# A change to a kernel

A Trainium2 kernel in raw Bass. Each change is traced through the code before it is run; then its result is given, and at the end why.

## The inputs

The reference program's inputs, by name, type and shape:

~~~text
L0_attn_x: float32 [32, 256, 128]
L0_attn_W_in: float32 [512, 128]
L0_attn_conv_w: float32 [256, 1, 4]
L0_attn_conv_b: float32 [256]
L0_attn_W_x: float32 [288, 256]
L0_attn_W_dt: float32 [256, 256]
L0_attn_b_dt: float32 [256]
L0_attn_A_log: float32 [256, 16]
L0_attn_D: float32 [256]
L0_attn_W_out: float32 [128, 256]
L0_ffn_w_gate: float32 [128, 8]
L0_ffn_w1: float32 [8, 128, 256]
L0_ffn_w3: float32 [8, 128, 256]
L0_ffn_w2: float32 [8, 256, 128]
~~~

## The kernel

This version passes the check below. Parts that the changes do not touch are left out, as marked.

~~~python
import concourse.bass as bass
from concourse import mybir
from contextlib import ExitStack
F32 = mybir.dt.float32
F32R = mybir.dt.float32r
I32 = mybir.dt.int32
U32 = mybir.dt.uint32
ALU = mybir.AluOpType
ACT = mybir.ActivationFunctionType
AX_X = mybir.AxisListType.X
P = 128
BATCH, SEQ, D = 32, 256, 128
TOKENS = BATCH * SEQ
TILES = TOKENS // P
GROUP = 512
GROUPS = TOKENS // GROUP
GT = GROUP // P
SPG = GROUP // SEQ
INNER, STATE, TAPS = 256, 16, 4
HALVES = INNER // P
EXPERTS, HID, TOP_K = 8, 256, 2
SLOTS = 512
PAIRS = TOKENS * TOP_K
MOE_TILES = (PAIRS + EXPERTS * (SLOTS - 1)) // SLOTS
EPS = 1e-5
QUARTERS = 4
FILLED = 16 * 2 * GT
QT = TILES // QUARTERS
ROW = D + EXPERTS
STEPS_A = 3
EXP_CAP = 40.0
SLOT3 = 3
REGION = TOKENS + SLOTS
CHUNKS = ((0, 1), (1, 2), (3, 1))
SETUP_AT = (5, 7, 9)
GATHERS = (7, 0, 6, 5, 1, 2, 3, 4)
EARLY = (5, 6, 7)
STORES = (0, 1, 5, 2, 6, 3, 7, 4)
ADDS_LAST = 2 * min(EARLY) + 2
CHAIN = 7
def block_kernel(nc, x, W_in, conv_w, conv_b, W_x, W_dt, b_dt, A_log, D_skip, W_out,
                 w_gate, w1, w3, w2, out):
    xs_dram = nc.dram_tensor("moe_in", (EXPERTS * REGION, ROW), F32, kind="Internal").ap()
    ys_dram = nc.dram_tensor("moe_out", (MOE_TILES * SLOTS, D), F32, kind="Internal").ap()
    ctx = ExitStack()
    with ctx:
        def sb(name, shape, dt=F32):
            return ctx.enter_context(nc.sbuf_tensor(name, shape, dt))
        def pb(name):
            return ctx.enter_context(nc.psum_tensor(name, [P, 2 * GROUP], F32))
        def sem(name):
            return ctx.enter_context(nc.semaphore(name))
        xacc = sb("xacc", [P, TILES, D])
        xnT = sb("xnT", [P, TOKENS])
        xn = sb("xn", [P, TILES * ROW])
        xn_row = xn[:, :].rearrange("p (t r) -> p t r", r=ROW)
# ... lines 57 to 67 left out
        slot_u = sb("slot_u", [P, TOP_K, TILES], U32)
        eid_i = sb("eid_i", [P, MOE_TILES], I32)
        src_i = sb("src_i", [P, MOE_TILES], I32)
        back_u = sb("back_u", [P, TOP_K, TILES], U32)
        pad_i = sb("pad_i", [P, EXPERTS], I32)
        nbdt = sb("nbdt", [P, HALVES])
        bdt05 = sb("bdt05", [P, HALVES])
        chosen = sb("chosen", [P, TOP_K, TILES, EXPERTS])
        sf = sb("sf", [P, TOP_K, TILES])
        move_row = sb("move_row", [P, EXPERTS])
        zrow = sb("zrow", [P, 1, ROW])
        tile_oh = sb("tile_oh", [P, MOE_TILES, EXPERTS])
        slot_pe = sb("slot_pe", [P, GT, EXPERTS])
        slot_p = sb("slot_p", [P, 2, GT])
        acc = sb("acc", [P, HALVES, GROUP])
        xc = sb("xc", [P, SLOT3, HALVES, GROUP])
# ... lines 84 to 92 left out
        whi = sb("whi", [P, 2, 2 * HID], F32R)
        wlo = sb("wlo", [P, 2, 2 * HID], F32R)
        xhi = sb("xhi", [P, 2, SLOTS], F32R)
        xlo = sb("xlo", [P, 2, SLOTS], F32R)
        def in_xn(at, n):
            return xn[:, at:at + n]
        w13 = [in_xn(512 * b, 512) for b in range(2)]
        w2b = [in_xn(1024 + 256 * b, 256) for b in range(2)]
        xs = [in_xn(1536 + GT * ROW * b, GT * ROW).rearrange("p (j r) -> p j r", j=GT) for b in range(2)]
        sil = in_xn(2624, 1024)
        hid = [in_xn(3648 + 1024 * b, 1024) for b in range(2)]
        yo = [in_xn(5696 + 512 * b, 512) for b in range(2)]
        def flat(t):
            return t.rearrange("p a b -> p (a b)")
        win_raw = flat(acc[:, :, :])[:, 0:512].rearrange("p (a b) -> p a b", a=4)
# ... lines 108 to 116 left out
        iot = flat(al[:, :, :])[:, 256:640].bitcast(I32)
        ones64 = flat(al[:, :, :])[:, 640:704]
        thr = flat(al[:, :, :])[:, 704:832].rearrange("p (e m) -> p e m", e=EXPERTS)
        rev = flat(al[:, :, :])[:, 832:840]
        tix = flat(al[:, :, :])[:, 840:840 + MOE_TILES]
        nte = flat(al[:, :, :])[:, 896:904]
        nti = flat(al[:, :, :])[:, 904:912]
        reg0 = flat(al[:, :, :])[:, 912:920]
        eid_f = flat(al[:, :, :])[:, 920:920 + MOE_TILES]
        row_f = flat(al[:, :, :])[:, 960:960 + MOE_TILES]
# ... lines 127 to 136 left out
        L = je(hbuf[:, 0, :])
        L2 = je(hbuf[:, 1, :])
        oh1, oh2 = chosen[:, 0], chosen[:, 1]
        msk = je(y2[:, 0, :])
        tmp = je(y2[:, 1, :])
        tot = je(sz[:, 2, 0, :])
        inc = je(sz[:, 2, 1, :])
        m1 = gbuf[:, 1, 0:64]
        m2 = gbuf[:, 1, 64:128]
        c1 = gbuf[:, 1, 128:192]
        dlt = gbuf[:, 1, 320:384]
        den = gbuf[:, 1, 384:448]
        prob = flat(xc[:, 2, :, :])[:, 936:936 + 64]
        cmp_m = flat(xc[:, 2, :, :])[:, 0:EXPERTS * 16].rearrange("p (e m) -> p e m", e=EXPERTS)
        cmp_t = flat(xc[:, 2, :, :])[:, 128:128 + MOE_TILES * EXPERTS].rearrange("p (t e) -> p t e", e=EXPERTS)
        cmp_s = flat(xc[:, 2, :, :])[:, 512:512 + MOE_TILES * EXPERTS].rearrange("p (t e) -> p t e", e=EXPERTS)
        tail = flat(xc[:, 2, :, :])[:, 896:896 + MOE_TILES]
        PA, PB, PC, PD = pb("PA"), pb("PB"), pb("PC"), pb("PD")
# ... lines 155 to 158 left out
        s_zrow = sem("s_zrow")
        s_fill = sem("s_fill")
        s_cst = sem("s_cst")
# ... lines 162 to 175 left out
        s_slot = sem("s_slot")
        s_eid = sem("s_eid")
        s_tab = sem("s_tab")
        s_back = sem("s_back")
        s_scat = sem("s_scat")
        s_xp = sem("s_xp")
        s_z = sem("s_z")
# ... lines 183 to 200 left out
        s_w13 = [sem(f"s_w13_{b}") for b in range(2)]
        s_w2 = [sem(f"s_w2_{b}") for b in range(2)]
        s_xs = [sem(f"s_xs_{b}") for b in range(2)]
        s_ys = [sem(f"s_ys_{b}") for b in range(2)]
        s_whi = sem("s_whi")
        s_wlo = sem("s_wlo")
        s_T = sem("s_T")
# ... lines 208 to 210 left out
        s_h3 = sem("s_h3")
        s_sil = sem("s_sil")
        s_hid = sem("s_hid")
        s_y = sem("s_y")
        s_yc = sem("s_yc")
        s_pe = sem("s_pe")
        s_ps = sem("s_ps")
        s_got = [sem(f"s_got_{k}") for k in range(GROUPS // 2)]
        s_store = sem("s_store")
        x_q = x.rearrange("b l d -> (b l) d").rearrange("(q j p) d -> q p j d", q=QUARTERS, p=P)
        out_t = out.rearrange("b l d -> (b l) d").rearrange("(j p) d -> p j d", p=P)
        ys_tile = ys_dram.rearrange("(t j p) d -> p t j d", p=P, j=GT)
        ctx.enter_context(nc.allow_non_contiguous_dma(reason="three vectors of 256 elements"))
        block = ctx.enter_context(nc.Block())
        def mixer(eng, step, first, last):
            def whole(g):
                step(g, g % SLOT3, g + 1 < GROUPS, 0 <= g < GROUPS, 1 <= g <= GROUPS, g >= 2)
            start = max(first, 2)
            for g in range(first, min(start, last)):
                whole(g)
            turns = max(min(last, GROUPS - 1) - start, 0) // SLOT3
            if turns:
                with eng.Fori(0, turns) as i:
                    for k in range(SLOT3):
                        step(i * SLOT3 + (start + k), (start + k) % SLOT3, True, True, True, True)
            for g in range(start + turns * SLOT3, last):
                whole(g)
        @block.sync
        def _(sp):
# ... lines 240 to 260 left out
            def load_up(t, b, first):
                e = entry(eid_i, t, EXPERTS - 1)
                row = entry(src_i, t, EXPERTS * REGION - SLOTS)
                if not first:
                    sp.wait_ge(s_whi, t - 1)
                    sp.wait_ge(s_wlo, t - 1)
                dst = w13[b].rearrange("p (a h) -> p a h", a=2)
                sp.dma_start(dst[:, 0, :], w1[bass.ds(e, 1)].rearrange("e d h -> d (e h)")).then_inc(s_w13[b], 16)
                sp.dma_start(dst[:, 1, :], w3[bass.ds(e, 1)].rearrange("e d h -> d (e h)")).then_inc(s_w13[b], 16)
                if not first:
                    sp.wait_ge(s_T, t - 1)
                    sp.wait_ge(s_pe, t - 1)
                sp.dma_start(xs[b],
                             xs_dram[bass.ds(row, SLOTS), :].rearrange("(j p) d -> p j d", p=P)).then_inc(s_xs[b], 16)
            def load_down(t, b, first):
                e = entry(eid_i, t, EXPERTS - 1)
                if not first:
                    sp.wait_ge(s_y, t - 1)
                sp.dma_start(w2b[b].rearrange("p (o k d) -> p o k d", o=1, k=HALVES),
                             w2[bass.ds(e, 1)].rearrange("e (k p) d -> p e k d", p=P)).then_inc(s_w2[b], 16)
            def store(t, b):
                sp.wait_ge(s_yc, t + 1)
                dst = ys_tile[:, t:t + 1] if isinstance(t, int) else ys_tile[:, bass.ds(t, 1)]
                sp.dma_start(dst, yo[b].rearrange("p (o j d) -> p o j d", o=1, j=GT)).then_inc(s_ys[b], 16)
            sp.wait_ge(s_eid, 1)
            sp.wait_ge(s_zrow, 1)
            for e in range(EXPERTS):
                row = entry(pad_i, e, EXPERTS * REGION - SLOTS)
                sp.dma_start(xs_dram[bass.ds(row, SLOTS), :].rearrange("(j p) d -> p j d", p=P),
                             zrow[:, :, :].broadcast_to([P, GT, ROW])).then_inc(s_fill, 16)
            sp.wait_ge(s_fill, 16 * EXPERTS)
            sp.wait_ge(s_scat, 16 * TOP_K * TILES)
            load_up(0, 0, True)
            load_down(0, 0, True)
# ... lines 295 to 297 left out
            load_up(3, 1, False)
            with sp.Fori(0, (MOE_TILES - 5) // 2) as i:
                load_down(i * 2 + 2, 0, False)
                store(i * 2, 0)
                load_up(i * 2 + 4, 0, False)
                load_down(i * 2 + 3, 1, False)
                store(i * 2 + 1, 1)
                load_up(i * 2 + 5, 1, False)
            t = MOE_TILES - 3
            load_down(t, 0, False)
            store(t - 2, 0)
            load_up(t + 2, 0, False)
            load_down(t + 1, 1, False)
            store(t - 1, 1)
            load_down(t + 2, 0, False)
            for t in range(MOE_TILES - 3, MOE_TILES):
                store(t, t % 2)
            for k in STORES:
                sp.wait_ge(s_add, 2 * k + 3)
                sp.wait_ge(s_got[k], FILLED * TOP_K)
                at = slice(2 * k * GT, (2 * k + 2) * GT)
                sp.dma_start(out_t[:, at], xacc[:, at]).then_inc(s_store, 16)
            sp.wait_ge(s_store, 16 * (GROUPS // 2))
        @block.gpsimd
        def _(gp):
            gp.memset(ident[:, :], 0.0).then_inc(s_cst, 1)
            gp.memset(tri, 0.0).then_inc(s_cst, 1)
            gp.memset(ones_pp, 1.0).then_inc(s_cst, 1)
            gp.memset(inv16, 1.0 / STATE).then_inc(s_cst, 1)
            gp.memset(ones64, 1.0).then_inc(s_cst, 1)
            gp.iota(iot[:, 0:128], [[0, EXPERTS], [SLOTS, 16]], base=0, channel_multiplier=0).then_inc(s_cst, 1)
            gp.iota(iot[:, 128:128 + EXPERTS], [[-1, EXPERTS]], base=EXPERTS, channel_multiplier=0).then_inc(s_cst, 1)
            gp.iota(iot[:, 256:256 + MOE_TILES], [[1, MOE_TILES]], base=0, channel_multiplier=0).then_inc(s_cst, 1)
            gp.iota(iot[:, 320:320 + EXPERTS], [[REGION, EXPERTS]], base=0, channel_multiplier=0).then_inc(s_cst, 1)
            gp.wait_ge(s_cst, 9)
            gp.affine_select(out=ident[:, :], in_=ident[:, :], compare_op=ALU.not_equal, fill=1.0,
                             base=0, pattern=[[-1, P]], channel_multiplier=1).then_inc(s_cst, 1)
            gp.affine_select(out=tri, in_=tri, compare_op=ALU.is_ge, fill=1.0,
                             base=0, pattern=[[-1, P]], channel_multiplier=1).then_inc(s_cst, 1)
            for n, (q0, qn) in enumerate(CHUNKS):
                gp.wait_ge(s_slot, n + 1)
                for j in range(q0 * QT, (q0 + qn) * QT):
                    for k in range(TOP_K):
                        gp.indirect_dma_start(xs_dram, bass.IndirectOffsetOnAxis(ap=slot_u[:, k, j:j + 1], axis=0),
                                              xn_row[:, j, :], None).then_inc(s_scat, 16)
            def step(t, n, b, more):
                gp.wait_ge(s_whi, t + 1)
                if not (isinstance(t, int) and t < 2):
                    gp.wait_ge(s_h3, t - 1)
                gp.tensor_tensor(wlo[:, b, :], w13[b], whi[:, b, :].bitcast(F32), ALU.subtract).then_inc(s_wlo, 1)
            step(0, 0, 0, True)
            step(1, 0, 1, True)
            with gp.Fori(0, (MOE_TILES - 3) // 2) as i:
                step(i * 2 + 2, i + 1, 0, True)
                step(i * 2 + 3, i + 1, 1, True)
            step(MOE_TILES - 1, 0, 0, False)
            gp.wait_ge(s_back, TOP_K)
            gp.wait_ge(s_ys[0], 16 * ((MOE_TILES + 1) // 2))
            gp.wait_ge(s_ys[1], 16 * (MOE_TILES // 2))
            def gather(k, c):
                if c:
                    gp.wait_ge(s_got[k], FILLED)
                elif k not in EARLY:
                    gp.wait_ge(s_add, 2 * k + 3)
                for tile in range(2 * k * GT, 2 * (k + 1) * GT):
                    gp.indirect_dma_start(
                        xacc[:, tile, :], None, ys_dram,
                        bass.IndirectOffsetOnAxis(ap=back_u[:, c, tile:tile + 1], axis=0),
                        compute_op=ALU.add).then_inc(s_got[k], 16)
            for n, k in enumerate(GATHERS):
                gather(k, 0)
                if n:
                    gather(GATHERS[n - 1], 1)
            gather(GATHERS[-1], 1)
        @block.tensor
        def _(pe):
            def setup(r):
# ... lines 375 to 394 left out
                            last = pe.matmul(PB[:, ib * 256:(ib + 1) * 256], wx_raw[:, kb, ib * P:(ib + 1) * P],
                                             wdtT[:, kb, :], start=(kb == 0), stop=(kb == 1))
                last.then_inc(s_wtp, 1)
            pe.wait_ge(s_cst, 11)
            pe.wait_ge(s_wg, 16)
            def logits(g):
                pe.wait_ge(s_xnT, g + 1)
                q = g * GT // QT
                if q >= 2:
                    pe.wait_ge(s_lcp, q - 1)
                for j in range(GT * g, GT * g + GT):
                    at = (q + 1) % 2 * 512 + j * EXPERTS
                    last = pe.matmul(PC[:, at:at + EXPERTS], xnT[:, j * P:(j + 1) * P],
                                     wg[:, :], start=True, stop=True)
                last.then_inc(s_lg, 1)
# ... lines 410 to 552 left out
        def _(act):
# ... lines 554 to 570 left out
            def softmax_exp(n):
                q0, qn = CHUNKS[n]
                J = slice(q0 * QT, (q0 + qn) * QT)
# ... lines 574 to 681 left out
        def _(ve):
            count = [0]
            def link(ins):
                count[0] += 1
                ins.then_inc(s_dve, 1)
                ve.wait_ge(s_dve, count[0])
            ve.memset(zrow[:, :, :], 0.0).then_inc(s_zrow, 1)
            ve.sem_inc(s_add, 1)
            def statistics(q):
                ve.wait_ge(s_x[q] if q else s_x0, 16)
                for j in range(QT):
                    if q == 0 and j == QT // 2:
                        ve.wait_ge(s_x[q], 16)
                    last = ve.bn_stats(st[:, j, :], xacc[:, q * QT + j, :])
                link(last)
                for j in range(QT):
                    last = ve.bn_aggr(mv[:, j, :], st[:, j, :])
                link(last)
                ve.tensor_scalar(var, mv[:, :, 1], EPS, None, ALU.add).then_inc(s_var, 1)
                ve.wait_ge(s_var, q + 1)
                ve.wait_ge(s_std, q + 1)
                link(ve.reciprocal(rst, std))
                link(ve.tensor_tensor(nrt, rst, rst, ALU.mult))
                link(ve.tensor_tensor(nrt, nrt, var, ALU.mult))
                link(ve.tensor_scalar(nrt, nrt, -0.5, 1.5, ALU.mult, ALU.add))
                link(ve.tensor_tensor(rst, rst, nrt, ALU.mult))
# ... lines 708 to 715 left out
            def norm(q):
                statistics(q)
                scale(q)
            def pick(logit, best, oh, t_, c_, shape):
                rev_b = rev.unsqueeze(1).broadcast_to(shape)
                link(ve.reduce_max(best, logit, AX_X))
                link(ve.tensor_tensor(t_, logit, best.unsqueeze(2).broadcast_to(shape), ALU.is_equal))
                link(ve.tensor_tensor(t_, t_, rev_b, ALU.mult))
                link(ve.reduce_max(c_, t_, AX_X))
                link(ve.tensor_tensor(oh, rev_b, c_.unsqueeze(2).broadcast_to(shape), ALU.is_equal))
            def take_logits(q):
                ve.wait_ge(s_lg, (q + 1) * QT // GT)
                at, Q = (q + 1) % 2 * 512, slice(q * QT, (q + 1) * QT)
                ve.tensor_copy(L[:, Q, :], je(PC[:, at:at + 512])[:, Q, :]).then_inc(s_lcp, 1)
            def chunk(n):
                q0, qn = CHUNKS[n]
                return q0 * QT, qn * QT, slice(q0 * QT, (q0 + qn) * QT)
            def choose(n):
                j0, jn, J = chunk(n)
                shape = [P, jn, EXPERTS]
                ve.wait_ge(s_lcp, (j0 + jn) // QT)
                pick(L[:, J, :], m1[:, J], oh1[:, J, :], tmp[:, J, :], c1[:, J], shape)
                link(ve.scalar_tensor_tensor(L2[:, J, :], oh1[:, J, :], -3.0e38, L[:, J, :], ALU.mult, ALU.add))
                pick(L2[:, J, :], m2[:, J], oh2[:, J, :], tmp[:, J, :], c1[:, J], shape)
                ve.tensor_tensor(msk[:, J, :], oh1[:, J, :], oh2[:, J, :], ALU.add).then_inc(s_msk, 1)
                ve.tensor_tensor(dlt[:, J], m2[:, J], m1[:, J], ALU.subtract).then_inc(s_dlt, 1)
            def place(n):
                j0, jn, J = chunk(n)
# ... lines 744 to 755 left out
                    link(ve.reduce_sum(sf[:, k, J], L2[:, J, :], AX_X))
                ve.wait_ge(s_edl, n + 1)
                link(ve.tensor_scalar(c1[:, J], den[:, J], 1.0, None, ALU.add))
                link(ve.reciprocal(prob[:, J], c1[:, J]))
                link(ve.tensor_tensor(c1[:, J], prob[:, J], den[:, J], ALU.mult))
                link(ve.tensor_tensor(L2[:, J, :], oh1[:, J, :], prob[:, J].unsqueeze(2).broadcast_to(shape), ALU.mult))
                link(ve.tensor_tensor(tmp[:, J, :], oh2[:, J, :], c1[:, J].unsqueeze(2).broadcast_to(shape), ALU.mult))
                link(ve.tensor_tensor(xn_row[:, J, D:ROW], L2[:, J, :], tmp[:, J, :], ALU.add))
                ve.tensor_copy(slot_u[:, :, J], sf[:, :, J]).then_inc(s_slot, 1)
            def chain(g, slot, part):
                prv = (slot + 2) % SLOT3
                gates = thg[:, prv]
                def step(ins):
                    ins.then_inc(s_ch, 1)
                def after(n):
                    ve.wait_ge(s_ch, g * CHAIN - CHAIN + n)
                if part == 0:
                    ve.wait_ge(s_th, g)
                    step(ve.scalar_tensor_tensor(gbuf[:, :, :], th[:, :, :], -1.0, xc[:, prv], ALU.add, ALU.mult))
                    ve.wait_ge(s_al, g)
                    step(ve.tensor_scalar(al[:, :, :], al[:, :, :], 0.01, 0.99, ALU.max, ALU.min))
                elif part == 1:
                    after(2)
                    step(ve.memset(al[:, :, :].rearrange("p a (s l) -> p a s l", s=SPG)[:, :, :, 0], 0.0))
                    ve.wait_ge(s_thg, g)
                    step(ve.scalar_tensor_tensor(gbuf[:, :, :], gates[:, 0:1, :].broadcast_to([P, HALVES, GROUP]), 1.0,
                                                 gbuf[:, :, :], ALU.add, ALU.mult))
                elif part == 2:
                    after(4)
                    step(ve.tensor_tensor_scan(hbuf[:, :, :].rearrange("p a b -> p (a b)"),
                                               al[:, :, :].rearrange("p a b -> p (a b)"),
                                               gbuf[:, :, :].rearrange("p a b -> p (a b)"), 0.0, ALU.mult, ALU.add))
                elif part == 3:
                    after(5)
                    step(ve.scalar_tensor_tensor(ybuf[:, :, :], gates[:, 1:2, :].broadcast_to([P, HALVES, GROUP]), 1.0,
                                                 hbuf[:, :, :], ALU.add, ALU.mult))
                else:
                    after(6)
                    for c_ in range(HALVES):
                        last = ve.scalar_tensor_tensor(ybuf[:, c_, :], xc[:, prv, c_, :], dsk8[:, c_:c_ + 1],
                                                       ybuf[:, c_, :], ALU.mult, ALU.add)
                    step(last)
                    after(7)
                    ve.wait_ge(s_out, g)
                    ve.tensor_tensor(y2[:, :, :], ybuf[:, :, :], sz[:, prv], ALU.mult).then_inc(s_y2, 1)
            def softplus(g):
                ve.wait_ge(s_ln, g + 1)
                for c_ in range(HALVES):
                    last = ve.scalar_tensor_tensor(ebuf[:, c_, :], PC[:, c_ * GROUP:(c_ + 1) * GROUP],
                                                   nbdt[:, c_:c_ + 1], ebuf[:, c_, :], ALU.max, ALU.add)
                last.then_inc(s_dt, 1)
            def tap(g, j, c_):
                if c_ == 0:
                    if j == 1:
                        ve.wait_ge(s_tap0, g + 2)
                    else:
                        ve.wait_ge(s_cv, g * 2 + j + 1)
                a_v = acc[:, c_, :].rearrange("p (s l) -> p s l", s=SPG)[:, :, j:SEQ]
                p_v = PA[:, c_ * GROUP:(c_ + 1) * GROUP].rearrange("p (s l) -> p s l", s=SPG)
                ins = ve.scalar_tensor_tensor(a_v, p_v[:, :, 0:SEQ - j], cw[:, c_, TAPS - 1 - j:TAPS - j],
                                              a_v, ALU.mult, ALU.add)
                if c_ == HALVES - 1:
                    ins.then_inc(s_taps if j == TAPS - 1 else s_cv, 1)
            def add_out(g):
                static = isinstance(g, int)
                ve.wait_ge(s_out, g)
                if static and (g - 2) // 2 in EARLY:
                    ve.wait_ge(s_got[(g - 2) // 2], FILLED * TOP_K)
                at = bass.ds(g * GT - 2 * GT, GT) if not static else slice((g - 2) * GT, (g - 1) * GT)
                ve.tensor_tensor(xacc[:, at, :], PB[:, 0:GROUP].rearrange("p (j d) -> p j d", j=GT),
                                 xacc[:, at, :], ALU.add).then_inc(s_add, 1)
            def mix(g, slot, a, b, c, d):
                if a:
                    tap(g, 1, 0)
# ... lines 830 to 859 left out
                    tap(g, j, 1)
                softplus(g)
            norm(0)
            ve.wait_ge(s_cst, 11)
            ve.tensor_copy(thr, iot[:, 0:128].rearrange("p (e m) -> p e m", e=EXPERTS))
            ve.tensor_copy(rev, iot[:, 128:128 + EXPERTS])
            ve.tensor_copy(tix, iot[:, 256:256 + MOE_TILES])
            link(ve.tensor_copy(reg0, iot[:, 320:320 + EXPERTS]))
            norm(1)
            take_logits(0)
            choose(0)
# ... lines 871 to 893 left out
            link(ve.scalar_tensor_tensor(row_f, tix, float(SLOTS), row_f, ALU.mult, ALU.add))
            link(ve.tensor_scalar(tail, row_f, float(EXPERTS * REGION), None, ALU.is_lt))
            link(ve.tensor_tensor(row_f, row_f, tail, ALU.mult))
            link(ve.tensor_copy(src_i[:, :], row_f))
            link(ve.tensor_scalar(eid_f, eid_f, float(EXPERTS - 1), None, ALU.min))
            link(ve.tensor_tensor(pad_f, cnt, reg0, ALU.add))
            link(ve.tensor_copy(pad_i[:, :], pad_f))
            ve.tensor_copy(eid_i[:, :], eid_f).then_inc(s_eid, 1)
            link(ve.tensor_scalar(eid_f, eid_f, -1.0, float(EXPERTS), ALU.mult, ALU.add))
            link(ve.tensor_tensor(tile_oh[:, :, :], eid_f.unsqueeze(2).broadcast_to(te), rev.unsqueeze(1).broadcast_to(te),
                                  ALU.is_equal))
            move = move_row[:, :]
            link(ve.tensor_tensor(move, nti, nte, ALU.subtract))
            ve.scalar_tensor_tensor(move, move, float(SLOTS), reg0, ALU.mult, ALU.subtract).then_inc(s_tab, 1)
            mixer(ve, mix, 0, 1)
            ve.wait_ge(s_tab, 1)
            ve.wait_ge(s_slot, len(CHUNKS))
            ve.wait_ge(s_eid, 1)
            mixer(ve, mix, 1, STEPS_A - 1)
            mixer(ve, mix_before_experts, STEPS_A - 1, STEPS_A)
            def low(t, b, first):
                ve.wait_ge(s_xhi, t + 1)
                if not first:
                    ve.wait_ge(s_h3, t - 1)
                ve.tensor_tensor(xlo[:, b, :], PD[:, 0:512], xhi[:, b, :].bitcast(F32), ALU.subtract).then_inc(s_xlo, 1)
            def glu(t, b, first):
                ve.wait_ge(s_h3, t + 1)
                ve.wait_ge(s_sil, t + 1)
                if not first:
                    ve.wait_ge(s_y, t - 1)
                ve.tensor_tensor(hid[b], sil, PB[:, :], ALU.mult).then_inc(s_hid, 1)
            def own_p(t, n, b):
                ve.wait_ge(s_xs[b], n * 16 + 16)
                if not (isinstance(t, int) and t == 0):
                    ve.wait_ge(s_ps, t)
                at = slice(t, t + 1) if isinstance(t, int) else bass.ds(t, 1)
                ve.tensor_tensor(slot_pe[:, :, :], xs[b][:, :, D:ROW],
                                 tile_oh[:, at, :].broadcast_to([P, GT, EXPERTS]), ALU.mult).then_inc(s_pe, 1)
            def sum_p(t, b):
                ve.wait_ge(s_pe, t + 1)
                if not (isinstance(t, int) and t < 2):
                    ve.wait_ge(s_yc, t - 1)
                ve.reduce_sum(slot_p[:, b, :], slot_pe[:, :, :], AX_X).then_inc(s_ps, 1)
            def scale_y(t, n, b, first):
                ve.wait_ge(s_y, t + 1)
                ve.wait_ge(s_ps, t + 1)
                if not first:
                    ve.wait_ge(s_ys[b], n * 16)
                ve.tensor_tensor(yo[b].rearrange("p (j d) -> p j d", j=GT),
                                 PD[:, 512:1024].rearrange("p (j d) -> p j d", j=GT),
                                 slot_p[:, b, :].unsqueeze(2).broadcast_to([P, GT, D]), ALU.mult).then_inc(s_yc, 1)
            def tile_step_v(t, n, b, early=False, last=False):
                glu(t, b, early)
                if not last:
                    low(t + 1, 1 - b, early and t == 0)
                    own_p(t + 1, n + b, 1 - b)
                if not (early and t == 0):
                    scale_y(t - 1, n + b - 1, 1 - b, early or (isinstance(t, int) and t < 3))
                if not last:
                    sum_p(t + 1, 1 - b)
            def back(k):
                link(ve.tensor_tensor(L2, chosen[:, k], move.unsqueeze(1).broadcast_to([P, TILES, EXPERTS]), ALU.mult))
                link(ve.reduce_sum(c1, L2, AX_X))
                link(ve.tensor_tensor(sf[:, k, :], sf[:, k, :], c1, ALU.add))
                ve.tensor_copy(back_u[:, k, :], sf[:, k, :]).then_inc(s_back, 1)
            own_p(0, 0, 0)
            sum_p(0, 0)
            held = STEPS_A - 1
            low(0, 0, True)
            chain(held, held % SLOT3, 1)
            for t in range(2):
                tile_step_v(t, t // 2, t % 2, early=True)
                chain(held, held % SLOT3, 2 + t)
            tile_step_v(2, 1, 0)
            chain(held, held % SLOT3, 4)
            with ve.Fori(0, (MOE_TILES - 5) // 2) as i:
                tile_step_v(i * 2 + 3, i + 1, 1)
                tile_step_v(i * 2 + 4, i + 2, 0)
            back(0)
            tile_step_v(MOE_TILES - 2, (MOE_TILES - 2) // 2, 1)
            back(1)
            ve.wait_ge(s_back, TOP_K)
            tile_step_v(MOE_TILES - 1, (MOE_TILES - 1) // 2, 0, last=True)
            scale_y(MOE_TILES - 1, (MOE_TILES - 1) // 2, 0, False)
            mixer(ve, mix, STEPS_A, ADDS_LAST)
            for g in range(ADDS_LAST, GROUPS + 2):
                mix(g, g % SLOT3, g + 1 < GROUPS, g < GROUPS, g <= GROUPS, True)
_INS = ['L0_attn_x', 'L0_attn_W_in', 'L0_attn_conv_w', 'L0_attn_conv_b', 'L0_attn_W_x', 'L0_attn_W_dt',
        'L0_attn_b_dt', 'L0_attn_A_log', 'L0_attn_D', 'L0_attn_W_out', 'L0_ffn_w_gate', 'L0_ffn_w1',
        'L0_ffn_w3', 'L0_ffn_w2']
_OUTS = [((BATCH, SEQ, D), 'float32')]
def kernel(**inputs):
# ... lines 986 to 991 left out
    for name in _INS:
        a = _np.ascontiguousarray(inputs[name])
        arrays[f"in_{name}_dram"] = a
        args.append(nc.dram_tensor(f"in_{name}_dram", a.shape, _mybir.dt.from_np(a.dtype), kind="ExternalInput").ap())
    for i, (shape, dtype) in enumerate(_OUTS):
        dt = _mybir.dt.from_np(_np.dtype(dtype))
        args.append(nc.dram_tensor(f"out_{i}_dram", shape, dt, kind="ExternalOutput").ap())
# ... lines 999 to 1002 left out
~~~

## The check

Each version is built for the chip and then run in the instruction-level simulator with its race detector on. The run must end, and the outputs must be finite and agree with the reference within bounds. A version can fail by a data race, a semaphore race, a deadlock, NaN or inf, wrong values, a read of memory that it has not written, or a refusal by the build. The simulator fills memory that was never written with NaN and refuses most reads of bytes that still belong to an earlier tile.

## Change 1, to the kernel above

~~~diff
--- before.py
+++ after.py
@@ -26,22 +26,27 @@
 QUARTERS = 4
 FILLED = 16 * 2 * GT
 QT = TILES // QUARTERS
-ROW = D + EXPERTS
-STEPS_A = 3
+OWN, SHARE, HOME = D, D + 2, D + 4
+ROW = D + 5
+PAD_ROWS = P
+STEPS_A = 10
 EXP_CAP = 40.0
 SLOT3 = 3
 REGION = TOKENS + SLOTS
 CHUNKS = ((0, 1), (1, 2), (3, 1))
 SETUP_AT = (5, 7, 9)
-GATHERS = (7, 0, 6, 5, 1, 2, 3, 4)
+BLOCK = 2 * GT
+BLOCKS = TILES // BLOCK
+SUMS = (5, 6, 7, 0, 1, 2, 3, 4)
 EARLY = (5, 6, 7)
-STORES = (0, 1, 5, 2, 6, 3, 7, 4)
-ADDS_LAST = 2 * min(EARLY) + 2
+STORES = (0, 1, 2, 3, 4, 5, 6, 7)
+GOTS = 4
+OUTS = 4
 CHAIN = 7
 def block_kernel(nc, x, W_in, conv_w, conv_b, W_x, W_dt, b_dt, A_log, D_skip, W_out,
                  w_gate, w1, w3, w2, out):
     xs_dram = nc.dram_tensor("moe_in", (EXPERTS * REGION, ROW), F32, kind="Internal").ap()
-    ys_dram = nc.dram_tensor("moe_out", (MOE_TILES * SLOTS, D), F32, kind="Internal").ap()
+    yt_dram = nc.dram_tensor("moe_out", (PAIRS + PAD_ROWS, D), F32, kind="Internal").ap()
     ctx = ExitStack()
     with ctx:
         def sb(name, shape, dt=F32):
@@ -68,16 +73,16 @@
         slot_u = sb("slot_u", [P, TOP_K, TILES], U32)
         eid_i = sb("eid_i", [P, MOE_TILES], I32)
         src_i = sb("src_i", [P, MOE_TILES], I32)
-        back_u = sb("back_u", [P, TOP_K, TILES], U32)
+        dst_u = sb("dst_u", [P, MOE_TILES, GT], U32)
         pad_i = sb("pad_i", [P, EXPERTS], I32)
         nbdt = sb("nbdt", [P, HALVES])
         bdt05 = sb("bdt05", [P, HALVES])
         chosen = sb("chosen", [P, TOP_K, TILES, EXPERTS])
         sf = sb("sf", [P, TOP_K, TILES])
-        move_row = sb("move_row", [P, EXPERTS])
         zrow = sb("zrow", [P, 1, ROW])
-        tile_oh = sb("tile_oh", [P, MOE_TILES, EXPERTS])
-        slot_pe = sb("slot_pe", [P, GT, EXPERTS])
+        tile_r = sb("tile_r", [P, MOE_TILES])
+        mine = sb("mine", [P, GT, TOP_K])
+        part = sb("part", [P, GT, TOP_K])
         slot_p = sb("slot_p", [P, 2, GT])
         acc = sb("acc", [P, HALVES, GROUP])
         xc = sb("xc", [P, SLOT3, HALVES, GROUP])
@@ -99,9 +104,11 @@
         w13 = [in_xn(512 * b, 512) for b in range(2)]
         w2b = [in_xn(1024 + 256 * b, 256) for b in range(2)]
         xs = [in_xn(1536 + GT * ROW * b, GT * ROW).rearrange("p (j r) -> p j r", j=GT) for b in range(2)]
-        sil = in_xn(2624, 1024)
-        hid = [in_xn(3648 + 1024 * b, 1024) for b in range(2)]
-        yo = [in_xn(5696 + 512 * b, 512) for b in range(2)]
+        sil = in_xn(2600, 1024)
+        hid = [in_xn(3624 + 1024 * b, 1024) for b in range(2)]
+        yo = [in_xn(5672 + 512 * b, 512).rearrange("p (j d) -> p j d", j=GT) for b in range(OUTS)]
+        got = [in_xn(BLOCK * TOP_K * D * b, BLOCK * TOP_K * D).rearrange("p (j k d) -> p j k d", j=BLOCK, k=TOP_K)
+               for b in range(GOTS)]
         def flat(t):
             return t.rearrange("p a b -> p (a b)")
         win_raw = flat(acc[:, :, :])[:, 0:512].rearrange("p (a b) -> p a b", a=4)
@@ -146,7 +153,6 @@
         c1 = gbuf[:, 1, 128:192]
         dlt = gbuf[:, 1, 320:384]
         den = gbuf[:, 1, 384:448]
-        prob = flat(xc[:, 2, :, :])[:, 936:936 + 64]
         cmp_m = flat(xc[:, 2, :, :])[:, 0:EXPERTS * 16].rearrange("p (e m) -> p e m", e=EXPERTS)
         cmp_t = flat(xc[:, 2, :, :])[:, 128:128 + MOE_TILES * EXPERTS].rearrange("p (t e) -> p t e", e=EXPERTS)
         cmp_s = flat(xc[:, 2, :, :])[:, 512:512 + MOE_TILES * EXPERTS].rearrange("p (t e) -> p t e", e=EXPERTS)
@@ -176,7 +182,6 @@
         s_slot = sem("s_slot")
         s_eid = sem("s_eid")
         s_tab = sem("s_tab")
-        s_back = sem("s_back")
         s_scat = sem("s_scat")
         s_xp = sem("s_xp")
         s_z = sem("s_z")
@@ -201,7 +206,7 @@
         s_w13 = [sem(f"s_w13_{b}") for b in range(2)]
         s_w2 = [sem(f"s_w2_{b}") for b in range(2)]
         s_xs = [sem(f"s_xs_{b}") for b in range(2)]
-        s_ys = [sem(f"s_ys_{b}") for b in range(2)]
+        s_ys = [sem(f"s_ys_{b}") for b in range(OUTS)]
         s_whi = sem("s_whi")
         s_wlo = sem("s_wlo")
         s_T = sem("s_T")
@@ -213,13 +218,17 @@
         s_hid = sem("s_hid")
         s_y = sem("s_y")
         s_yc = sem("s_yc")
-        s_pe = sem("s_pe")
+        s_mine = sem("s_mine")
+        s_part = sem("s_part")
         s_ps = sem("s_ps")
-        s_got = [sem(f"s_got_{k}") for k in range(GROUPS // 2)]
+        s_dst = sem("s_dst")
+        s_half = sem("s_half")
+        s_full = sem("s_full")
+        s_got = [sem(f"s_got_{k}") for k in range(BLOCKS)]
         s_store = sem("s_store")
         x_q = x.rearrange("b l d -> (b l) d").rearrange("(q j p) d -> q p j d", q=QUARTERS, p=P)
         out_t = out.rearrange("b l d -> (b l) d").rearrange("(j p) d -> p j d", p=P)
-        ys_tile = ys_dram.rearrange("(t j p) d -> p t j d", p=P, j=GT)
+        yt_t = yt_dram[0:PAIRS, :].rearrange("(t p k) d -> p t k d", p=P, k=TOP_K)
         ctx.enter_context(nc.allow_non_contiguous_dma(reason="three vectors of 256 elements"))
         block = ctx.enter_context(nc.Block())
         def mixer(eng, step, first, last):
@@ -269,7 +278,8 @@
                 sp.dma_start(dst[:, 1, :], w3[bass.ds(e, 1)].rearrange("e d h -> d (e h)")).then_inc(s_w13[b], 16)
                 if not first:
                     sp.wait_ge(s_T, t - 1)
-                    sp.wait_ge(s_pe, t - 1)
+                    sp.wait_ge(s_part, t - 1)
+                    sp.wait_ge(s_dst, t - 1)
                 sp.dma_start(xs[b],
                              xs_dram[bass.ds(row, SLOTS), :].rearrange("(j p) d -> p j d", p=P)).then_inc(s_xs[b], 16)
             def load_down(t, b, first):
@@ -278,10 +288,6 @@
                     sp.wait_ge(s_y, t - 1)
                 sp.dma_start(w2b[b].rearrange("p (o k d) -> p o k d", o=1, k=HALVES),
                              w2[bass.ds(e, 1)].rearrange("e (k p) d -> p e k d", p=P)).then_inc(s_w2[b], 16)
-            def store(t, b):
-                sp.wait_ge(s_yc, t + 1)
-                dst = ys_tile[:, t:t + 1] if isinstance(t, int) else ys_tile[:, bass.ds(t, 1)]
-                sp.dma_start(dst, yo[b].rearrange("p (o j d) -> p o j d", o=1, j=GT)).then_inc(s_ys[b], 16)
             sp.wait_ge(s_eid, 1)
             sp.wait_ge(s_zrow, 1)
             for e in range(EXPERTS):
@@ -298,26 +304,29 @@
             load_up(3, 1, False)
             with sp.Fori(0, (MOE_TILES - 5) // 2) as i:
                 load_down(i * 2 + 2, 0, False)
-                store(i * 2, 0)
                 load_up(i * 2 + 4, 0, False)
                 load_down(i * 2 + 3, 1, False)
-                store(i * 2 + 1, 1)
                 load_up(i * 2 + 5, 1, False)
             t = MOE_TILES - 3
             load_down(t, 0, False)
-            store(t - 2, 0)
             load_up(t + 2, 0, False)
             load_down(t + 1, 1, False)
-            store(t - 1, 1)
             load_down(t + 2, 0, False)
-            for t in range(MOE_TILES - 3, MOE_TILES):
-                store(t, t % 2)
+            def fetch(n):
+                k = SUMS[n]
+                if n >= GOTS:
+                    sp.wait_ge(s_full, n - GOTS + 1)
+                sp.dma_start(got[n % GOTS], yt_t[:, k * BLOCK:(k + 1) * BLOCK]).then_inc(s_got[k], 16)
+            for b in range(OUTS):
+                sp.wait_ge(s_ys[b], 16 * GT * len(range(b, MOE_TILES, OUTS)))
+            for n in range(BLOCKS):
+                fetch(n)
             for k in STORES:
+                sp.wait_ge(s_full, SUMS.index(k) + 1)
                 sp.wait_ge(s_add, 2 * k + 3)
-                sp.wait_ge(s_got[k], FILLED * TOP_K)
-                at = slice(2 * k * GT, (2 * k + 2) * GT)
+                at = slice(k * BLOCK, (k + 1) * BLOCK)
                 sp.dma_start(out_t[:, at], xacc[:, at]).then_inc(s_store, 16)
-            sp.wait_ge(s_store, 16 * (GROUPS // 2))
+            sp.wait_ge(s_store, 16 * BLOCKS)
         @block.gpsimd
         def _(gp):
             gp.memset(ident[:, :], 0.0).then_inc(s_cst, 1)
@@ -329,7 +338,9 @@
             gp.iota(iot[:, 128:128 + EXPERTS], [[-1, EXPERTS]], base=EXPERTS, channel_multiplier=0).then_inc(s_cst, 1)
             gp.iota(iot[:, 256:256 + MOE_TILES], [[1, MOE_TILES]], base=0, channel_multiplier=0).then_inc(s_cst, 1)
             gp.iota(iot[:, 320:320 + EXPERTS], [[REGION, EXPERTS]], base=0, channel_multiplier=0).then_inc(s_cst, 1)
-            gp.wait_ge(s_cst, 9)
+            gp.iota(iot[:, 136:136 + TILES], [[TOP_K * P, TILES]], base=0, channel_multiplier=TOP_K).then_inc(s_cst, 1)
+            gp.iota(iot[:, 200:201], [[0, 1]], base=PAIRS, channel_multiplier=1).then_inc(s_cst, 1)
+            gp.wait_ge(s_cst, 11)
             gp.affine_select(out=ident[:, :], in_=ident[:, :], compare_op=ALU.not_equal, fill=1.0,
                              base=0, pattern=[[-1, P]], channel_multiplier=1).then_inc(s_cst, 1)
             gp.affine_select(out=tri, in_=tri, compare_op=ALU.is_ge, fill=1.0,
@@ -340,35 +351,20 @@
                     for k in range(TOP_K):
                         gp.indirect_dma_start(xs_dram, bass.IndirectOffsetOnAxis(ap=slot_u[:, k, j:j + 1], axis=0),
                                               xn_row[:, j, :], None).then_inc(s_scat, 16)
-            def step(t, n, b, more):
-                gp.wait_ge(s_whi, t + 1)
-                if not (isinstance(t, int) and t < 2):
-                    gp.wait_ge(s_h3, t - 1)
-                gp.tensor_tensor(wlo[:, b, :], w13[b], whi[:, b, :].bitcast(F32), ALU.subtract).then_inc(s_wlo, 1)
-            step(0, 0, 0, True)
-            step(1, 0, 1, True)
-            with gp.Fori(0, (MOE_TILES - 3) // 2) as i:
-                step(i * 2 + 2, i + 1, 0, True)
-                step(i * 2 + 3, i + 1, 1, True)
-            step(MOE_TILES - 1, 0, 0, False)
-            gp.wait_ge(s_back, TOP_K)
-            gp.wait_ge(s_ys[0], 16 * ((MOE_TILES + 1) // 2))
-            gp.wait_ge(s_ys[1], 16 * (MOE_TILES // 2))
-            def gather(k, c):
-                if c:
-                    gp.wait_ge(s_got[k], FILLED)
-                elif k not in EARLY:
+            for t in range(MOE_TILES):
+                gp.wait_ge(s_dst, t + 1)
+                gp.wait_ge(s_yc, t + 1)
+                for j in range(GT):
+                    gp.indirect_dma_start(yt_dram, bass.IndirectOffsetOnAxis(ap=dst_u[:, t, j:j + 1], axis=0),
+                                          yo[t % OUTS][:, j, :], None).then_inc(s_ys[t % OUTS], 16)
+            for n, k in enumerate(SUMS):
+                at = slice(k * BLOCK, (k + 1) * BLOCK)
+                gp.wait_ge(s_got[k], 16)
+                if k not in EARLY:
                     gp.wait_ge(s_add, 2 * k + 3)
-                for tile in range(2 * k * GT, 2 * (k + 1) * GT):
-                    gp.indirect_dma_start(
-                        xacc[:, tile, :], None, ys_dram,
-                        bass.IndirectOffsetOnAxis(ap=back_u[:, c, tile:tile + 1], axis=0),
-                        compute_op=ALU.add).then_inc(s_got[k], 16)
-            for n, k in enumerate(GATHERS):
-                gather(k, 0)
-                if n:
-                    gather(GATHERS[n - 1], 1)
-            gather(GATHERS[-1], 1)
+                gp.tensor_tensor(xacc[:, at, :], got[n % GOTS][:, :, 0, :], xacc[:, at, :], ALU.add).then_inc(s_half, 1)
+                gp.wait_ge(s_half, n + 1)
+                gp.tensor_tensor(xacc[:, at, :], got[n % GOTS][:, :, 1, :], xacc[:, at, :], ALU.add).then_inc(s_full, 1)
         @block.tensor
         def _(pe):
             def setup(r):
@@ -395,7 +391,7 @@
                             last = pe.matmul(PB[:, ib * 256:(ib + 1) * 256], wx_raw[:, kb, ib * P:(ib + 1) * P],
                                              wdtT[:, kb, :], start=(kb == 0), stop=(kb == 1))
                 last.then_inc(s_wtp, 1)
-            pe.wait_ge(s_cst, 11)
+            pe.wait_ge(s_cst, 13)
             pe.wait_ge(s_wg, 16)
             def logits(g):
                 pe.wait_ge(s_xnT, g + 1)
@@ -685,7 +681,6 @@
                 count[0] += 1
                 ins.then_inc(s_dve, 1)
                 ve.wait_ge(s_dve, count[0])
-            ve.memset(zrow[:, :, :], 0.0).then_inc(s_zrow, 1)
             ve.sem_inc(s_add, 1)
             def statistics(q):
                 ve.wait_ge(s_x[q] if q else s_x0, 16)
@@ -734,9 +729,9 @@
                 j0, jn, J = chunk(n)
                 shape = [P, jn, EXPERTS]
                 ve.wait_ge(s_lcp, (j0 + jn) // QT)
-                pick(L[:, J, :], m1[:, J], oh1[:, J, :], tmp[:, J, :], c1[:, J], shape)
+                pick(L[:, J, :], m1[:, J], oh1[:, J, :], tmp[:, J, :], xn_row[:, J, OWN], shape)
                 link(ve.scalar_tensor_tensor(L2[:, J, :], oh1[:, J, :], -3.0e38, L[:, J, :], ALU.mult, ALU.add))
-                pick(L2[:, J, :], m2[:, J], oh2[:, J, :], tmp[:, J, :], c1[:, J], shape)
+                pick(L2[:, J, :], m2[:, J], oh2[:, J, :], tmp[:, J, :], xn_row[:, J, OWN + 1], shape)
                 ve.tensor_tensor(msk[:, J, :], oh1[:, J, :], oh2[:, J, :], ALU.add).then_inc(s_msk, 1)
                 ve.tensor_tensor(dlt[:, J], m2[:, J], m1[:, J], ALU.subtract).then_inc(s_dlt, 1)
             def place(n):
@@ -756,11 +751,8 @@
                     link(ve.reduce_sum(sf[:, k, J], L2[:, J, :], AX_X))
                 ve.wait_ge(s_edl, n + 1)
                 link(ve.tensor_scalar(c1[:, J], den[:, J], 1.0, None, ALU.add))
-                link(ve.reciprocal(prob[:, J], c1[:, J]))
-                link(ve.tensor_tensor(c1[:, J], prob[:, J], den[:, J], ALU.mult))
-                link(ve.tensor_tensor(L2[:, J, :], oh1[:, J, :], prob[:, J].unsqueeze(2).broadcast_to(shape), ALU.mult))
-                link(ve.tensor_tensor(tmp[:, J, :], oh2[:, J, :], c1[:, J].unsqueeze(2).broadcast_to(shape), ALU.mult))
-                link(ve.tensor_tensor(xn_row[:, J, D:ROW], L2[:, J, :], tmp[:, J, :], ALU.add))
+                link(ve.reciprocal(xn_row[:, J, SHARE], c1[:, J]))
+                link(ve.tensor_tensor(xn_row[:, J, SHARE + 1], xn_row[:, J, SHARE], den[:, J], ALU.mult))
                 ve.tensor_copy(slot_u[:, :, J], sf[:, :, J]).then_inc(s_slot, 1)
             def chain(g, slot, part):
                 prv = (slot + 2) % SLOT3
@@ -820,7 +812,7 @@
                 static = isinstance(g, int)
                 ve.wait_ge(s_out, g)
                 if static and (g - 2) // 2 in EARLY:
-                    ve.wait_ge(s_got[(g - 2) // 2], FILLED * TOP_K)
+                    ve.wait_ge(s_full, SUMS.index((g - 2) // 2) + 1)
                 at = bass.ds(g * GT - 2 * GT, GT) if not static else slice((g - 2) * GT, (g - 1) * GT)
                 ve.tensor_tensor(xacc[:, at, :], PB[:, 0:GROUP].rearrange("p (j d) -> p j d", j=GT),
                                  xacc[:, at, :], ALU.add).then_inc(s_add, 1)
@@ -860,11 +852,15 @@
                     tap(g, j, 1)
                 softplus(g)
             norm(0)
-            ve.wait_ge(s_cst, 11)
+            ve.wait_ge(s_cst, 13)
             ve.tensor_copy(thr, iot[:, 0:128].rearrange("p (e m) -> p e m", e=EXPERTS))
             ve.tensor_copy(rev, iot[:, 128:128 + EXPERTS])
             ve.tensor_copy(tix, iot[:, 256:256 + MOE_TILES])
-            link(ve.tensor_copy(reg0, iot[:, 320:320 + EXPERTS]))
+            ve.tensor_copy(reg0, iot[:, 320:320 + EXPERTS])
+            ve.tensor_copy(xn_row[:, :, HOME], iot[:, 136:136 + TILES])
+            link(ve.memset(zrow[:, :, :], 0.0))
+            ve.tensor_copy(zrow[:, 0, HOME:HOME + 1], iot[:, 200:201]).then_inc(s_zrow, 1)
+            ve.wait_ge(s_zrow, 1)
             norm(1)
             take_logits(0)
             choose(0)
@@ -894,17 +890,14 @@
             link(ve.scalar_tensor_tensor(row_f, tix, float(SLOTS), row_f, ALU.mult, ALU.add))
             link(ve.tensor_scalar(tail, row_f, float(EXPERTS * REGION), None, ALU.is_lt))
             link(ve.tensor_tensor(row_f, row_f, tail, ALU.mult))
+            link(ve.tensor_scalar(tail, tail, -1.0, 1.0, ALU.mult, ALU.add))
+            link(ve.scalar_tensor_tensor(row_f, tail, cnt[:, 0:1], row_f, ALU.mult, ALU.add))
             link(ve.tensor_copy(src_i[:, :], row_f))
             link(ve.tensor_scalar(eid_f, eid_f, float(EXPERTS - 1), None, ALU.min))
             link(ve.tensor_tensor(pad_f, cnt, reg0, ALU.add))
             link(ve.tensor_copy(pad_i[:, :], pad_f))
             ve.tensor_copy(eid_i[:, :], eid_f).then_inc(s_eid, 1)
-            link(ve.tensor_scalar(eid_f, eid_f, -1.0, float(EXPERTS), ALU.mult, ALU.add))
-            link(ve.tensor_tensor(tile_oh[:, :, :], eid_f.unsqueeze(2).broadcast_to(te), rev.unsqueeze(1).broadcast_to(te),
-                                  ALU.is_equal))
-            move = move_row[:, :]
-            link(ve.tensor_tensor(move, nti, nte, ALU.subtract))
-            ve.scalar_tensor_tensor(move, move, float(SLOTS), reg0, ALU.mult, ALU.subtract).then_inc(s_tab, 1)
+            ve.tensor_scalar(tile_r[:, :], eid_f, -1.0, float(EXPERTS), ALU.mult, ALU.add).then_inc(s_tab, 1)
             mixer(ve, mix, 0, 1)
             ve.wait_ge(s_tab, 1)
             ve.wait_ge(s_slot, len(CHUNKS))
@@ -922,61 +915,82 @@
                 if not first:
                     ve.wait_ge(s_y, t - 1)
                 ve.tensor_tensor(hid[b], sil, PB[:, :], ALU.mult).then_inc(s_hid, 1)
-            def own_p(t, n, b):
+            def low_w(t, b, first):
+                ve.wait_ge(s_whi, t + 1)
+                if not first:
+                    ve.wait_ge(s_h3, t - 1)
+                ve.tensor_tensor(wlo[:, b, :], w13[b], whi[:, b, :].bitcast(F32), ALU.subtract).then_inc(s_wlo, 1)
+            def tile_at(t):
+                return slice(t, t + 1) if isinstance(t, int) else bass.ds(t, 1)
+            def match(t, n, b, first):
                 ve.wait_ge(s_xs[b], n * 16 + 16)
-                if not (isinstance(t, int) and t == 0):
+                if not first:
+                    ve.wait_ge(s_part, t)
+                    ve.wait_ge(s_dst, t)
+                ve.tensor_tensor(mine[:, :, :], xs[b][:, :, OWN:OWN + TOP_K],
+                                 tile_r[:, tile_at(t)].unsqueeze(2).broadcast_to([P, GT, TOP_K]),
+                                 ALU.is_equal).then_inc(s_mine, 1)
+            def share(t, b, first):
+                ve.wait_ge(s_mine, t + 1)
+                if not first:
                     ve.wait_ge(s_ps, t)
-                at = slice(t, t + 1) if isinstance(t, int) else bass.ds(t, 1)
-                ve.tensor_tensor(slot_pe[:, :, :], xs[b][:, :, D:ROW],
-                                 tile_oh[:, at, :].broadcast_to([P, GT, EXPERTS]), ALU.mult).then_inc(s_pe, 1)
-            def sum_p(t, b):
-                ve.wait_ge(s_pe, t + 1)
-                if not (isinstance(t, int) and t < 2):
+                ve.tensor_tensor(part[:, :, :], mine[:, :, :], xs[b][:, :, SHARE:SHARE + TOP_K],
+                                 ALU.mult).then_inc(s_part, 1)
+                ve.tensor_tensor(dst_u[:, tile_at(t), :], mine[:, :, 1].unsqueeze(1), xs[b][:, :, HOME].unsqueeze(1),
+                                 ALU.add).then_inc(s_dst, 1)
+            def sum_p(t, b, first):
+                ve.wait_ge(s_part, t + 1)
+                if not first:
                     ve.wait_ge(s_yc, t - 1)
-                ve.reduce_sum(slot_p[:, b, :], slot_pe[:, :, :], AX_X).then_inc(s_ps, 1)
-            def scale_y(t, n, b, first):
+                ve.reduce_sum(slot_p[:, b, :], part[:, :, :], AX_X).then_inc(s_ps, 1)
+            def scale_y(t, b, ring, used):
                 ve.wait_ge(s_y, t + 1)
                 ve.wait_ge(s_ps, t + 1)
-                if not first:
-                    ve.wait_ge(s_ys[b], n * 16)
-                ve.tensor_tensor(yo[b].rearrange("p (j d) -> p j d", j=GT),
-                                 PD[:, 512:1024].rearrange("p (j d) -> p j d", j=GT),
+                if used is not None:
+                    ve.wait_ge(s_ys[ring], used * (16 * GT))
+                ve.tensor_tensor(yo[ring], PD[:, 512:1024].rearrange("p (j d) -> p j d", j=GT),
                                  slot_p[:, b, :].unsqueeze(2).broadcast_to([P, GT, D]), ALU.mult).then_inc(s_yc, 1)
-            def tile_step_v(t, n, b, early=False, last=False):
+            def tile_step_v(t, n, b, ring, used, early=False, last=False):
+                if not last:
+                    low_w(t + 1, 1 - b, early and t == 0)
                 glu(t, b, early)
                 if not last:
+                    match(t + 1, n + b, 1 - b, False)
                     low(t + 1, 1 - b, early and t == 0)
-                    own_p(t + 1, n + b, 1 - b)
+                    share(t + 1, 1 - b, False)
                 if not (early and t == 0):
-                    scale_y(t - 1, n + b - 1, 1 - b, early or (isinstance(t, int) and t < 3))
+                    scale_y(t - 1, 1 - b, ring, used)
                 if not last:
-                    sum_p(t + 1, 1 - b)
-            def back(k):
-                link(ve.tensor_tensor(L2, chosen[:, k], move.unsqueeze(1).broadcast_to([P, TILES, EXPERTS]), ALU.mult))
-                link(ve.reduce_sum(c1, L2, AX_X))
-                link(ve.tensor_tensor(sf[:, k, :], sf[:, k, :], c1, ALU.add))
-                ve.tensor_copy(back_u[:, k, :], sf[:, k, :]).then_inc(s_back, 1)
-            own_p(0, 0, 0)
-            sum_p(0, 0)
+                    sum_p(t + 1, 1 - b, early and t == 0)
+            def static_step_v(t):
+                u = t - 1
+                tile_step_v(t, t // 2, t % 2, u % OUTS, u // OUTS if u >= OUTS else None, t < 2, t == MOE_TILES - 1)
+            match(0, 0, 0, True)
+            share(0, 0, True)
+            sum_p(0, 0, True)
+            low_w(0, 0, True)
             held = STEPS_A - 1
             low(0, 0, True)
             chain(held, held % SLOT3, 1)
             for t in range(2):
-                tile_step_v(t, t // 2, t % 2, early=True)
+                static_step_v(t)
                 chain(held, held % SLOT3, 2 + t)
-            tile_step_v(2, 1, 0)
+            static_step_v(2)
             chain(held, held % SLOT3, 4)
-            with ve.Fori(0, (MOE_TILES - 5) // 2) as i:
-                tile_step_v(i * 2 + 3, i + 1, 1)
-                tile_step_v(i * 2 + 4, i + 2, 0)
-            back(0)
-            tile_step_v(MOE_TILES - 2, (MOE_TILES - 2) // 2, 1)
-            back(1)
-            ve.wait_ge(s_back, TOP_K)
-            tile_step_v(MOE_TILES - 1, (MOE_TILES - 1) // 2, 0, last=True)
-            scale_y(MOE_TILES - 1, (MOE_TILES - 1) // 2, 0, False)
-            mixer(ve, mix, STEPS_A, ADDS_LAST)
-            for g in range(ADDS_LAST, GROUPS + 2):
+            opening = 2 * OUTS - 1
+            turns = (MOE_TILES - 1 - opening) // OUTS
+            for t in range(3, opening):
+                static_step_v(t)
+            with ve.Fori(0, turns) as i:
+                for k in range(OUTS):
+                    u = opening - 1 + k
+                    tile_step_v(i * OUTS + (opening + k), i * (OUTS // 2) + (opening + k) // 2, (opening + k) % 2,
+                                u % OUTS, i + u // OUTS)
+            for t in range(opening + turns * OUTS, MOE_TILES):
+                static_step_v(t)
+            t = MOE_TILES - 1
+            scale_y(t, t % 2, t % OUTS, t // OUTS)
+            for g in range(STEPS_A, GROUPS + 2):
                 mix(g, g % SLOT3, g + 1 < GROUPS, g < GROUPS, g <= GROUPS, True)
 _INS = ['L0_attn_x', 'L0_attn_W_in', 'L0_attn_conv_w', 'L0_attn_conv_b', 'L0_attn_W_x', 'L0_attn_W_dt',
         'L0_attn_b_dt', 'L0_attn_A_log', 'L0_attn_D', 'L0_attn_W_out', 'L0_ffn_w_gate', 'L0_ffn_w1',
~~~

### Trace

1. Hunks in order.
 - Constants: `ROW` 136→133, `STEPS_A` 3→10, `SUMS`, `STORES`, `GOTS = 4`, `OUTS = 4`; `ADDS_LAST` and `GATHERS` go.
 - DRAM: `ys_dram` becomes `yt_dram` of PAIRS+128 rows.
 - SBUF: `dst_u`, `tile_r`, `mine`, `part` replace `back_u`, `tile_oh`, `slot_pe`, `move_row`; `prob` goes.
 - Views of `xn`: `sil`, `hid`, `yo` move, `got` is new.
 - Semaphores: `s_mine`, `s_part`, `s_dst`, `s_half`, `s_full`, four `s_ys`; `s_pe` and `s_back` go.
 - SP: `store` goes, `fetch` arrives, `load_up` and final stores get new waits.
 - Pool: two iotas, scatters of `yo`, adds into `xacc`; its `wlo` step goes.
 - PE: `s_cst` wait 13.
 - Vector: `zrow`, `HOME`, `OWN`, `SHARE`, tail rows, `low_w`, `match`, `share`, new expert loop, tail loop over g.

2. Do the views fit? MOE_TILES = (16384 + 4088)//512 = 39. `xn` has 64·133 = 8512 floats. `xs` is 1536 + 2·532 = 2600, where `sil` starts; `hid` 3624 to 5672; `yo` 5672 + 4·512 = 7720. `got` is 4·2048 = 8192. All lie below 8512. The named SBUF buffers shrink overall.

3. `s_cst`: five memsets, six iotas, two affine_selects = 13; Pool waits at 11 after the iotas. The new iotas use `iot` 136:200 and 200:201, clear of 0:136, 256:295 and 320:328. Vector and PE wait 13, so these reads are covered.

4. Is every column of a scattered row written? Columns 128 and 129 come from `pick` (`OWN`, `OWN + 1`), 130 and 131 from the reciprocal and product, 132 from `tensor_copy(xn_row[:, :, HOME], ...)` before `choose(0)`. `s_slot` follows them all in `place`. `zrow` is memset under `link`, then its HOME column gets PAIRS+p, then `s_zrow`; SP waits for it. No column is left unwritten.

5. Values. `OWN` holds 8−e from `rev`; `tile_r` is 8−eid, range 1 to 8. Pad rows have OWN 0, so `mine` is 0 and the share is 0. `dst_u` = HOME + mine for k=1, HOME = 2·(128·t + p). Fetch reads `"(t p k) d -> p t k d"`, the same index. Tail tiles read row cnt[0], 512 pad rows of region 0, because `tail` is turned into 1−tail and multiplied by `cnt[:, 0:1]`. All finite and consistent; 16511 is exact in fp32.

6. Vector, first trips. `match(0)`, `share(0)`, `sum_p(0)`, `low_w(0)`, `low(0)`. Step t=0: `low_w(1)` waits `s_whi` 2; `glu(0)`; `match(1)` waits `s_xs[1]` 16, `s_part` 1, `s_dst` 1; `share(1)` waits `s_mine` 2 and `s_ps` 1; `sum_p(1)` first. Step 1: `match(2)` waits `s_xs[0]` 32; `scale_y(0)` ring 0, no reuse wait; `sum_p(2)` waits `s_yc` 1, just produced. No self-wait ahead of its producer.

7. Can moving `wlo` to Vector deadlock? `low_w(t+1)` precedes `glu(t)` and needs `s_whi` t+2. `load_up(t+1)` needs `s_wlo`, `s_part`, `s_dst` ≥ t, all from steps up to t−2 plus step t−2's `share(t−1)`. At t=2, `load_up(3)` needs counts of 2, produced in step 0. The printed waits close without a cycle. Scalar's rounding order (`tile_step`, `round_w`) is left out, so its side cannot be confirmed.

8. Middle and last trips. opening = 7, turns = 31//4 = 7, covering t = 7..34, then 35..38. At i=0, k=0: u=6, ring 2, used 1: `s_ys[2]` ≥ 64, tile 2's four DMAs. At i=3, k=2: t=21, u=20, ring 0, used 3+2 = 5, and 20//4 = 5; n = 6+4 = 10 = 21//2. Last: `scale_y(38)` ring 2, used 9, prior tiles 2..34 are nine. SP waits 10, 10, 10, 9 tiles times 64. Counts agree. Each wait is met only by all four DMAs of earlier tiles, since the next four on that ring need the following `s_yc`.

9. Pool scatter: it waits `s_dst` and `s_yc` at t+1, then issues four DMAs from `yo[t % OUTS]`. Within one DMA, are indices unique? Real rows are unique pairs; pads in 128 consecutive rows carry 128 distinct p. The warning in the Trainium skill, "DMA: Bandwidth & Descriptors", about a repeated index inside one DMA is therefore met.

10. Across DMAs? A tile with 52 real rows has j=1, 2, 3 all padding, each writing rows PAIRS..PAIRS+127. No wait separates those DMAs, and later tiles write the same rows. The same skill page says DMAs through one engine are not ordered in their writes. So these are overlapping unordered DRAM writes. They write zeros and `yt_t` stops at PAIRS, so no value depends on them. Whether the check counts them as a race depends on whether its detector resolves indirect destinations and orders one queue. The Trainium skill does not say what the detector does. This suspicion remains open.

11. Fetch and sums. `got` overlays weights, `xs`, `sil`, `hid` and `yo`. SP waits every scatter's completion first; each scatter follows `s_yc`, hence the expert work. `fetch(4)` waits `s_full` 1; `fetch(7)` waits 4. `s_full` 4 needs block 0 with `s_add` 3, met long before. Stores come after all fetches, and no sum waits a store.

12. Order of `xacc` adds. For k=5, Pool needs no `s_add`; `add_out(12)` is static and waits `s_full` 1. For k=6 and 7 it waits 2 and 3. Block 4 needs `s_add` 11, given by `add_out(11)`. Dynamic `add_out` in steps 2..7 touches groups 0..5 only, outside EARLY. Pool's second add waits `s_half` n+1, so the read of `xacc` after its write is ordered. Store 5 waits `s_full` 1 and `s_add` 13.

13. `STEPS_A = 10`: `mixer(ve, mix, 1, 9)` runs whole(1), 2..7 in two turns, whole(8); `mix_before_experts` does 9; held = 9, slot 0, `prv` 2. `chain(9)` counts 9·7−7+n as before. The tail covers 10..17 without gap. `back`, which used `L2` and `c1`, is gone, so nothing clobbers `hbuf` or `gbuf`. PE and Scalar bodies are left out.

14. Legality: new Pool adds use SBUF only; Vector's `low_w` takes two SBUF inputs starting at partition 0, like `low`'s F32R output; `scale_y` has one PSUM input. The U32 result of fp32 adds matches the earlier copy into `slot_u`.

15. Weighing: no certain failure appears on printed lines. The riskiest access is the repeated pad rows of `yt_dram`; it is a possible race report, while `yt_dram[0:PAIRS, :]` keeps them from every reader. The second doubt is unprinted Scalar order around `s_whi`. The forecast is a pass, with a data race as the main alternative.

Verdict before the run: it passes the check (chance of passing: 66 in 100).

### Result

The version failed with a data race.

~~~text
RaceCondition: Single-core race (core 0)
WRITE(moe_out) without proper synchronization with prior op WRITE(moe_out) that updates s_ys_0 to 96, but this WRITE only waited on s_ys_0 >= 64. Both are SDMA packets (numbered per (queue, engine) ring, over the whole run, in the order their producers registered them): prior is packet #145 on SWDGE queue 0 (qPoolDynamic) engine 2; current is packet #146 on SWDGE queue 0 (qPoolDynamic) engine 2: same ring (engine 2), but no packet from #145 up to (not including) #146 carries DMB or WB, and a bit on the later packet itself orders nothing before it. Remedy: DMB or WB on the earlier packet (or on [cut]
Prior Instruction I-1065 :  PL DMACopy out=[dt.float32@moe_out_set:[[128, 16512], [1, 128]]] in=[dt.float32@xn_set+5800:[[8512, 128], [1, 128]], dt.uint32@dst_u_set+17:[[156, 128], [1, 1]], R[Pool_last_index_1063]] queue=qPoolDynamic mode=Copy oob_is_err=True cce_op=AluOpType.bypass single_packet=False ant_dge_precooked=False  update:S[s_ys_0]+=16
Current Instruction I-1068 :  PL DMACopy out=[dt.float32@moe_out_set:[[128, 16512], [1, 128]]] in=[dt.float32@xn_set+5928:[[8512, 128], [1, 128]], dt.uint32@dst_u_set+18:[[156, 128], [1, 1]], R[Pool_last_index_1066]] queue=qPoolDynamic mode=Copy oob_is_err=True cce_op=AluOpType.bypass single_packet=False ant_dge_precooked=False  update:S[s_ys_0]+=16
~~~

## Trying a fix

Step 10 found it: packets #145 and #146 are the scatters at `dst_u_set+17` and `+18`, tile 4's j=1 and 2. The prior raises `s_ys_0` to 96; the current waited only for 64. Each scatter must land before the next, across tiles too. The message is cut.

~~~diff
--- before.py
+++ after.py
@@ -358,4 +358,5 @@
                     gp.indirect_dma_start(yt_dram, bass.IndirectOffsetOnAxis(ap=dst_u[:, t, j:j + 1], axis=0),
                                           yo[t % OUTS][:, j, :], None).then_inc(s_ys[t % OUTS], 16)
+                    gp.wait_ge(s_ys[t % OUTS], 16 * (t // OUTS * GT + j + 1))
             for n, k in enumerate(SUMS):
                 at = slice(k * BLOCK, (k + 1) * BLOCK)
~~~

Pool now waits for each scatter's full count before issuing another, so repeated pad rows are written in order within a tile and between tiles on different `s_ys`. For tile 4, j=1 the wait is 16·(4+2) = 96, as the message needs. Pool waits only on its own issued DMA, so no cycle arises. Later code, the later trips of the `Fori` over tiles and the block sums, has not yet been reached and may hide another fault. Chance of passing: 82 in 100.

The patched version passed the check.

The pass confirms that ordering the scatters removes the race; the patched version was not run on a chip. It adds more order than needed: "Each scatter must land before the next" is too broad, since scatters that name only real pair rows share no destination. Their overlap is given up. Separate dump rows per tile and j would keep it, but `HOME` alone cannot give them, since every tail tile reads the same pad rows of region 0. No such version was run.

## Why change 1 failed

Two writes of the same DRAM bytes need a completion wait between them; "DMA: Bandwidth & Descriptors" says that two DMAs through one engine are not ordered. Before the change, `store` wrote each tile to its own rows through `ys_tile[:, t:t + 1]`, so no two writes met. On a chip the order would be open too, but `yt_dram[0:PAIRS, :]` keeps the pad rows from every reader.

The trace in hindsight. Step 10 named the overlap and left it open; step 15 then weighed it below a pass because no value depends on those rows. The assumption was that a harmless overlap might not be reported.

The check's own text lists "a data race" separately from "wrong values", so unread rows are no defence. The skill page cited in step 10 had already ruled out queue order as a defence, so that half of the doubt should have counted as answered. Step 15's "no certain failure appears on printed lines" was wrong about the overlap, which does not depend on the data. The 39·512 − 16384 = 3584 padding slots lie in tail tiles of 512 pads or in at most eight partly filled tiles, one per expert. Some tile therefore has more than 128 pads for the 128 dump rows, and two of its four scatters name the same row.

The doubt about resolving indirect destinations was fair. The message prints the whole tensor, yet tile 4 is named rather than tile 0, which suggests that rows are resolved. The ring counts in step 8 and the column bounds in step 2 recount correctly, and the check reported no second fault in the patched version.

To carry over. When a change lets two DMAs write the same bytes, such as padding scattered to shared dump rows in DRAM, check that a wait for the first one's completion comes before the second is issued. With nothing that orders the second after the first one's completion, count the overlap as a race even if nothing reads those bytes.
